# A change to a kernel

A Trainium2 kernel in raw Bass. Each change is traced through the code before it is run; then its result is given, and at the end why.

## The inputs

From the reference program:

~~~python
kernel_name = 'mk_lm_tower_d1_tok_ids1024_r4_8f4f24'
~~~

The reference program's inputs, by name, type and shape:

~~~text
x: int32 [16, 512]
L0_tok_emb: float32 [8000, 256]
L0_attn_key: float32 [512, 2, 256]
L0_attn_value: float32 [512, 2, 256]
L0_attn_mag_q: float32 []
L0_attn_dir_q: float32 [256, 256]
L0_attn_A_q: float32 [8, 256]
L0_attn_B_q: float32 [256, 8]
L0_attn_bias_q: float32 [256]
L0_attn_mag_v: float32 []
L0_attn_dir_v: float32 [256, 256]
L0_attn_A_v: float32 [8, 256]
L0_attn_B_v: float32 [256, 8]
L0_attn_bias_v: float32 [256]
L0_attn_k_w: float32 [256, 256]
L0_attn_k_b: float32 [256]
L0_attn_out_w: float32 [256, 256]
L0_attn_out_b: float32 [256]
L0_ffn_gw1: float32 [64, 256]
L0_ffn_gb1: float32 [64]
L0_ffn_gw2: float32 [8, 64]
L0_ffn_gb2: float32 [8]
L0_ffn_qWm: float32 [256, 256]
L0_ffn_qU: float32 [8, 256, 16]
L0_ffn_qS: float32 [8, 16]
L0_ffn_qV: float32 [8, 16, 256]
L0_ffn_qb: float32 [256]
L0_ffn_kWm: float32 [256, 256]
L0_ffn_kU: float32 [8, 256, 16]
L0_ffn_kS: float32 [8, 16]
L0_ffn_kV: float32 [8, 16, 256]
L0_ffn_kb: float32 [256]
L0_ffn_vWm: float32 [256, 256]
L0_ffn_vU: float32 [8, 256, 16]
L0_ffn_vS: float32 [8, 16]
L0_ffn_vV: float32 [8, 16, 256]
L0_ffn_vb: float32 [256]
L0_ffn_oWm: float32 [256, 256]
L0_ffn_oU: float32 [8, 256, 16]
L0_ffn_oS: float32 [8, 16]
L0_ffn_oV: float32 [8, 16, 256]
L0_ffn_ob: float32 [256]
~~~

## The kernel

This version passes the check below. Parts that the changes do not touch are left out, as marked.

~~~python
from contextlib import ExitStack
import numpy as np
import concourse.bass as bass
from concourse import mybir
F32, BF16, I32, U32 = mybir.dt.float32, mybir.dt.bfloat16, mybir.dt.int32, mybir.dt.uint32
ALU, ACT, AX = mybir.AluOpType, mybir.ActivationFunctionType, mybir.AxisListType
P = 128
BATCH, SEQ, D = 16, 512, 256
HEADS, HD = 16, 16
EXPERTS, RANK, GATE_H = 8, 16, 64
DORA_R = 8
TOK = 512
NT = TOK // P
ITEMS = BATCH * SEQ // TOK
KC = D // P
GROUPS, GH = 4, 4
SPLIT = 96
MASK0, MAX0, KALL = 96, 104, 106
SCALE = HD ** -0.5
EPS = 1e-5
FAR = 2.0 ** 40
PARTS = dict(q=(0, 0, 0, 1, 1, 2), k=(2, 0, 1, 0, 1, 0))
ROOT_STEPS = 12
NPROB = 8
def have(m):
    return 0 <= m < ITEMS
def weave(a, b):
    keyed = [((i + 0.5) / len(x), j, i, tok) for j, x in enumerate((a, b)) for i, tok in enumerate(x)]
    return [tok for _, _, _, tok in sorted(keyed, key=lambda e: e[:3])]
class Phase:
    def __init__(self, second):
        self.second = second
        self.blocks = 16 if second else 4
        self.steps = self.blocks // 4
        self.bank_of = dict(x="T", m="T", q0="A", k0="B", ct1="A", o0="B", o1="A", wo="B", q1="A", k1="B",
                            ct0="B", v0="A", v1="B", t0="A", t1="B", wq="A", wk="B", wv="A", pl="B")
        self.chain = dict(ms=1, x=1) if second else dict(ms=1, x=1, pns=2, lns=2, nm=1)
        self.use, self.chained = {}, {}
        count = {"T": 0, "A": 0, "B": 0}
        links = 0
        for n in range(-1, ITEMS + 1):
            for tok in self.tokens(n):
                kind, m, x = tok
                if kind in self.bank_of:
                    count[self.bank_of[kind]] += 1
                    self.use[kind, m, x] = count[self.bank_of[kind]]
                if kind == "M" and x[1] == self.blocks - 1:
                    self.chained["ms", m, x[0]] = links
                    links += self.chain["ms"]
                elif kind in self.chain:
                    self.chained[kind, m, x] = links
                    links += self.chain[kind]
    def roots(self, n):
        return [] if self.second else [("nm", n, i) for i in range(ROOT_STEPS)]
    def first_work(self, n, g):
        items, late, roots = [], [], self.roots(n)
        if g == 0:
            if have(n + 1) and n >= 1:
                items.append(("sw", n + 1, 0))
            items.append(("vc", n, 3))
            if n >= 1:
                items += [("ct1", n - 1, 0), ("o0", n - 1, 0), ("o1", n - 1, 0), ("lns", n - 1, 0)]
                late.append(("st", n - 1, 0))
            if have(n + 2):
                late.append(("pa", n + 2, 0))
        if g == 1:
            if have(n + 1):
                items += [("q1", n + 1, 0), ("k1", n + 1, 0), ("qm", n + 1, 1), ("km", n + 1, 1)]
            items = weave(items, ([("pns", n + 2, 0)] if have(n + 2) else []) + roots[:3])
        if g == 2:
            if have(n + 1):
                items += [("sw", n + 1, 1), ("v0", n + 1, 0), ("v1", n + 1, 0)]
            items = weave(items, roots[3:]) + ([("pna", n + 2, 0)] if have(n + 2) else [])
            late += [("rs", n, 0)] + ([("ps", n + 2, 0)] if have(n + 2) else [])
            if have(n + 3):
                late.append(("prep", n + 3, 0))
            late.append(("rb", n, 0))
        if g == 3:
            items.append(("ct0", n, 0))
            if n >= 1:
                items.append(("lna", n - 1, 0))
            if have(n + 2):
                items += [("t0", n + 2, 0), ("t1", n + 2, 0)]
            if n >= 1:
                items.append(("pl", n - 1, 0))
                late.append(("s2", n - 1, 0))
            if have(n + 2):
                items += [(x, n + 2, 0) for x in ("q0", "k0", "qm", "km")]
            if have(n + 1):
                late += [("vc", n + 1, i) for i in range(3)]
            if have(n + 3):
                late.append(("pg", n + 3, 0))
        return items, late
    def second_work(self, n, g):
        items, late = [], []
        if g == 0:
            items.append(("vc", n, 3))
            if have(n + 1):
                items += [(x, n + 1, 0) for x in ("q0", "k0", "qm", "km")]
                late.append(("sw", n + 1, 0))
            if have(n + 2):
                items.insert(0, ("prep", n + 2, 0))
        if g == 1:
            if n >= 1:
                items += [("ct1", n - 1, 0), ("o0", n - 1, 0), ("o1", n - 1, 0)]
                late.append(("st", n - 1, 0))
            items.append(("wo", n, 0))
        if g == 2:
            items.append(("rs", n, 0))
            if have(n + 1):
                items += [("q1", n + 1, 0), ("k1", n + 1, 0), ("qm", n + 1, 1), ("km", n + 1, 1)]
                late.append(("sw", n + 1, 1))
            late.append(("rb", n, 0))
        if g == 3:
            items.append(("ct0", n, 0))
            if have(n + 1):
                items += [("v0", n + 1, 0), ("v1", n + 1, 0)]
                late += [("vc", n + 1, i) for i in range(3)]
            if have(n + 2):
                items += [(x, n + 2, 0) for x in ("t0", "t1", "wq", "wk", "wv")]
        return items, late
    def tokens(self, n):
        if n == -1:
            prepare = lambda m: ([(x, m, 0) for x in ("prep", "pg", "pa", "ps", "pns")] + self.roots(m - 2)
                                 + [(x, m, 0) for x in ("pna", "t0", "t1")]
                                 + [(x, m, 0) for x in ("wq", "wk", "wv") if self.second])
            half = lambda m, c: [(f"q{c}", m, 0), (f"k{c}", m, 0), ("qm", m, c), ("km", m, c), ("sw", m, c)]
            out = prepare(0) + half(0, 0) + half(0, 1) + [("sr", 0, 0), ("sr", 0, 1), ("v0", 0, 0), ("v1", 0, 0)]
            out += [("vc", 0, 0), ("vc", 0, 1), ("vc", 0, 2), ("sr", 0, 2)] + prepare(1)
            if not self.second:
                out += half(1, 0) + [("prep", 2, 0), ("pg", 2, 0)]
            out += [("M", 0, (g, k)) for g in range(2) for k in range(self.blocks)]
            return out + [("m", 0, 0), ("md", 0, 0)]
        if n == ITEMS:
            out = [("pv", n - 1, (3, self.steps - 1)), ("x", n - 1, 3), ("ct1", n - 1, 0), ("o0", n - 1, 0), ("o1", n - 1, 0)]
            if not self.second:
                out += [("lns", n - 1, 0)] + self.roots(n) + [("lna", n - 1, 0), ("pl", n - 1, 0)]
            return out + [("st", n - 1, 0), ("s2", n - 1, 0)]
        out = []
        for g in range(GROUPS):
            ahead = lambda d: (n + (g + d) // 4, (g + d) % 4)
            before = (n, g - 1) if g else (n - 1, 3)
            started = [tok for tok in [("sr", *ahead(3)), ("md", *ahead(1))] if have(tok[1])]
            more, late = self.second_work(n, g) if self.second else self.first_work(n, g)
            turned = [("x", *before)] if have(before[0]) else []
            items = started + more[:1] + turned + more[1:]
            done = 0
            for k in range(self.blocks):
                out.append(("s", n, (g, k)))
                if k % 4 == 1:
                    step = g * self.steps + k // 4 - 1
                    if step >= 0:
                        out.append(("pv", n, (step // self.steps, step % self.steps)))
                    elif n > 0:
                        out.append(("pv", n - 1, (3, self.steps - 1)))
                if have(ahead(2)[0]):
                    out.append(("M", ahead(2)[0], (ahead(2)[1], k)))
                if k == 0 and have(ahead(1)[0]):
                    out.append(("m", *ahead(1)))
                if k >= 1:
                    upto = (k * len(items)) // (self.blocks - 1)
                    out += items[done:upto]
                    done = upto
            out += late
        return out
    def run(self, engine, handlers):
        def emit(template, reg):
            for kind, m, x in self.tokens(template):
                if kind not in handlers:
                    continue
                if reg is None:
                    value = lambda f, m=m: f(m)
                    item = m
                else:
                    def value(f, m=m):
                        a, b = f(m), f(m + 1)
                        assert a > 0 and f(m + ITEMS - 6) == a + (b - a) * (ITEMS - 6), kind
                        return reg * (b - a) + (a - 2 * (b - a)) if b != a else a
                    item = reg + (m - 2) if m != 2 else reg
                if isinstance(x, tuple):
                    handlers[kind](item, value, *x)
                else:
                    handlers[kind](item, value, x)
# ... lines 184 to 190 left out
def tower(nc, ctx, io, out):
    sb = lambda name, shape, dt: ctx.enter_context(nc.sbuf_tensor(name, shape, dt))
    ps = lambda name: ctx.enter_context(nc.psum_tensor(name, [P, 512], F32))
    sem = lambda name: ctx.enter_context(nc.semaphore(name))
    dram = lambda name, shape, dt: nc.dram_tensor(name, shape, dt, kind="Internal").ap()
# ... lines 196 to 216 left out
    W = {a: sb(f"w_{a}", [P, KC, D], F32) for a in "qkvo"}
# ... lines 218 to 245 left out
    def rsqrt_steps(eng, dst, var, tmp, y):
        magic = tmp.bitcast(I32)
        steps = [lambda: eng.tensor_scalar(magic, var.bitcast(I32), 1, None, ALU.logical_shift_right),
                 lambda: eng.tensor_scalar(y.bitcast(I32), magic, -1.0, float(0x5F3759DF), ALU.mult, ALU.add)]
        for i in range(3):
            to = dst if i == 2 else y
            steps += [lambda: eng.tensor_tensor(tmp, y, y, ALU.mult),
                      lambda: eng.scalar_tensor_tensor(out=tmp, in0=tmp, scalar=-0.5, in1=var, op0=ALU.mult, op1=ALU.mult),
                      lambda to=to: eng.scalar_tensor_tensor(out=to, in0=tmp, scalar=1.5, in1=y, op0=ALU.add, op1=ALU.mult)]
        return steps
    s_late = sem("su_late_loads")
    def setup():
# ... lines 258 to 268 left out
        with nc.Block() as block:
            @block.sync
            def _(sp):
                half = lambda w: w.rearrange("(c p) o -> p c o", p=P)
                loads = [(ident[:], io["c_ident"]), (mask_f[:], io["c_mask"])]
                for i, a in enumerate("qv"):
                    loads += [(A_t[a][:], io[f"a_A_{a}"]), (Bt_t[a][:], io[f"a_B_{a}T"]), (W[a][:], half(io[f"a_dir_{a}T"]))]
                    loads.append((mag[:, i:i + 1], io[f"a_mag_{a}"].to_broadcast([P, 1])))
                loads += [(W["k"][:], half(io["a_k_wT"])), (W["o"][:], half(io["a_out_wT"])), (mean_sel[:], io["c_mean"])]
                later = []
                for f, to in (("a", loads), ("f", later)):
                    for a in "qk":
                        to.append((bias_col[f, a][:], io[f"{f}_b{a}"].rearrange("(c p) -> p c", p=P)))
                    for a in "vo":
                        to.append((bias_row[f, a][:], io[f"{f}_b{a}"].rearrange("(a c) -> a c", a=1).to_broadcast([P, D])))
                for i, a in enumerate("qkvo"):
                    later += [(main[a][:], half(io[f"f_{a}WmT"])), (vall[a][:], io[f"f_{a}V"]), (uall[a][:], io[f"f_{a}UT"])]
                    later.append((sall[:, i:i + 1], io[f"f_{a}S"]))
                with nc.allow_non_contiguous_dma(reason="a few hundred bytes of biases"):
                    for to, of in loads:
# ... lines 289 to 301 left out
            def _(pool):
                nc.gpsimd.memset(kstack[MASK0:P], 1.0).then_inc(s_fill, 1)
# ... lines 304 to 306 left out
                def link(ins):
                    links[0] += 1
                    ins.then_inc(s_chain, 1)
                    dve.wait_ge(s_chain, links[0])
# ... lines 311 to 337 left out
            def _(pe):
                pe.wait_ge(s_w, setup.loads)
                for i, a in enumerate("qv"):
                    for c in range(KC):
                        last = nc.tensor.matmul(sc[i][:, c * D:(c + 1) * D], A_t[a][:, c * P:(c + 1) * P], Bt_t[a][:],
                                                start=True, stop=True)
                last.then_inc(s_pe, 1)
                pe.wait_ge(s_set, 2)
                nc.tensor.matmul(mx[0][:, 0:2], ones[:], ssum[:], start=True, stop=True).then_inc(s_pe, 1)
    def attention(second):
        ph = Phase(second)
        NB = ph.blocks
        pre = "f_" if second else "a_"
        fam = "f" if second else "a"
        s = {x: sem(pre + x) for x in (
            "score_ready", "exp_done", "max_ready", "max_done", "max_split", "pv_done", "ctx_copied",
            "qk_high", "qk_rest", "qk_parts", "v_copied", "chain", "xn_ready", "res_ready", "hout_ready",
            "hnew_ready", "uc_ready", "coef_ready", "waits_done", "pe_added")}
        free = {b: sem(f"{pre}bank{b}_free") for b in bank}
# ... lines 357 to 363 left out
        use = lambda kind, x=0: (lambda m: ph.use[kind, m, x])
        uc_order = [(kind[1], m) for n in range(-1, ITEMS + 1) for kind, m, _ in ph.tokens(n) if kind in ("wq", "wk", "wv", "wo")]
        uc_count = lambda m, a: uc_order.index((a, m)) + 1
        def hold(eng, semaphore, count):
            eng.wait_ge(semaphore, count)
            if not isinstance(count, int):
                eng.sem_inc(s["waits_done"])
        def before_use(eng, value, kind, x=0):
            first = value(lambda m: ph.use[kind, m, x] - 1)
            if not (isinstance(first, int) and first == 0):
                eng.wait_ge(free[ph.bank_of[kind]], value(lambda m: ph.use[kind, m, x] - 1))
        def wait_bank(eng, value, kind, x=0):
            eng.wait_ge(ready[ph.bank_of[kind]], value(use(kind, x)))
        with nc.Block() as block:
            @block.tensor
            def _(pe):
                mm = nc.tensor.matmul
                def read_out(value, kind, *operands):
                    for x in operands:
                        if ph.bank_of[x] != ph.bank_of[kind]:
                            pe.wait_ge(free[ph.bank_of[x]], value(use(x)))
                def score(m, value, g, k):
# ... lines 386 to 389 left out
                    block_no = lambda m: slot(m, g) * NB + k
                    if value(block_no) not in (0, 1) if isinstance(m, int) else True:
                        pe.wait_ge(s["exp_done"], value(lambda m: block_no(m) - 1))
                    to = sc[k % 2]
                    if second:
                        last = mm(to[:], kstack[0:KALL, g, j, t * P:(t + 1) * P], qstack[0:KALL, g, j, :], start=True, stop=True)
                    else:
                        for i in range(NT):
                            cols = slice(i * P, (i + 1) * P)
                            last = mm(to[:, cols], kstack[0:KALL, g, j, cols], qstack[0:KALL, g, j, cols], start=True, stop=True)
                    last.then_inc(s["score_ready"], 1)
                def maximum(m, value, g, k):
                    t, j = divmod(k, 4)
                    if k == 0:
                        pe.wait_ge(d_read[g], value(lambda m: 32 * (m + 1)))
                    block_no = lambda m: slot(m, g) * NB + k
                    if not isinstance(m, int) or block_no(m) > 1:
                        pe.wait_ge(s["max_done"], value(lambda m: block_no(m) - 1))
                    to = mx[k % 2]
                    if second:
                        last = mm(to[:], qstack[0:MAX0, g, j, t * P:(t + 1) * P], kstack[0:MAX0, g, j, :], start=True, stop=True)
                    else:
                        for i in range(NT):
                            cols = slice(i * P, (i + 1) * P)
                            last = mm(to[:, cols], qstack[0:MAX0, g, j, cols], kstack[0:MAX0, g, j, cols], start=True, stop=True)
                    last.then_inc(s["max_ready"], 1)
                def values(m, value, g, step):
                    first = lambda m: (slot(m, g) * ph.steps + step) * 4
                    pe.wait_ge(s["exp_done"], value(lambda m: first(m) + 4))
                    if step == 0:
                        pe.wait_ge(s["v_copied"], value(lambda m: slot(m, g) + 1))
                        if not isinstance(m, int) or slot(m, g) > 0:
                            pe.wait_ge(s["ctx_copied"], value(lambda m: slot(m, g)))
                    at = (g * ph.steps + step) * 4 % NPROB
                    for i in range(1 if second else NT):
                        for j in range(GH):
# ... lines 426 to 429 left out
                            else:
                                last = mm(ctxp[32 * j:32 * j + 32, cols], vp[:, i, h, :], prob[:, at + j, cols],
                                          start=True, stop=True)
                    last.then_inc(s["pv_done"], 1)
                def max_rows(m, value, g):
                    before_use(pe, value, "m", g)
                    pe.wait_ge(s["max_split"], value(lambda m: slot(m, g) + 1))
                    rows = bank["T"][0:2 * GH, :].bitcast(BF16)
                    for i in range(NT):
                        last = nc.tensor.transpose(rows[:, i * P:(i + 1) * P], mh[:, i, :, :].rearrange("p a j -> p (a j)"), identb[:])
                    last.then_inc(ready["T"], 1)
                def turn_context(m, value, g):
                    before_use(pe, value, "x", g)
                    pe.wait_ge(s["ctx_copied"], value(lambda m: slot(m, g) + 1))
                    for i in range(NT):
                        last = nc.tensor.transpose(bank["T"][:, i * P:(i + 1) * P], ctxS[:, i * P:(i + 1) * P], ident[:])
                    last.then_inc(ready["T"], 1)
                def turn_normal(c):
                    def f(m, value, _):
                        before_use(pe, value, f"ct{c}")
                        pe.wait_ge(free["T"], value(use("x", 2 * c + 1)))
                        to = bank[ph.bank_of[f"ct{c}"]]
                        for i in range(NT):
                            last = nc.tensor.transpose(to[:, i * P:(i + 1) * P], ctxn[:, i, c * P:(c + 1) * P], ident[:])
                        last.then_inc(ready[ph.bank_of[f"ct{c}"]], 1)
                    return f
                def turn_tokens(c):
                    def f(m, value, _):
                        before_use(pe, value, f"t{c}")
                        if second:
                            pe.wait_ge(d_x, value(lambda m: 16 * (m + 1)))
                        else:
                            pe.wait_ge(s["xn_ready"], value(lambda m: m + 1))
                        to = bank[ph.bank_of[f"t{c}"]]
                        for i in range(NT):
                            last = nc.tensor.transpose(to[:, i * P:(i + 1) * P], xn[:, i, c * P:(c + 1) * P], ident[:])
                        last.then_inc(ready[ph.bank_of[f"t{c}"]], 1)
                    return f
                def project_t(a, c):
                    def f(m, value, _):
                        before_use(pe, value, f"{a}{c}")
                        if c == 0:
                            read_out(value, f"{a}{c}", "t0", "t1", *(["w" + a] if second else []))
                        to = bank[ph.bank_of[f"{a}{c}"]]
                        for kc in range(KC):
                            last = mm(to[:], W[a][:, kc, c * P:(c + 1) * P], hnT[:, kc, :], start=(kc == 0), stop=(kc == KC - 1))
                        last.then_inc(ready[ph.bank_of[f"{a}{c}"]], 1)
                    return f
                def project(kind, a, half, src):
                    def f(m, value, _):
                        before_use(pe, value, kind)
                        if kind == "v0" and second:
                            read_out(value, kind, "wv")
                        if kind == "o0":
                            read_out(value, kind, "ct0", "ct1", *(["wo"] if second else []))
                        to = bank[ph.bank_of[kind]]
                        for i in (2 * half, 2 * half + 1):
                            for kc in range(KC):
                                last = mm(to[:, (i % 2) * D:(i % 2 + 1) * D], src[:, kc, i * P:(i + 1) * P], W[a][:, kc, :],
                                          start=(kc == 0), stop=(kc == KC - 1))
                        last.then_inc(ready[ph.bank_of[kind]], 1)
                    return f
                def experts(a):
                    def f(m, value, _):
                        before_use(pe, value, "w" + a)
                        pe.wait_ge(s["uc_ready"], value(lambda m: uc_count(m, a)))
                        to = bank[ph.bank_of["w" + a]]
                        for c in range(KC):
                            last = mm(to[:, c * D:(c + 1) * D], vall[a][:, c * P:(c + 1) * P], uc[a][:], start=True, stop=True)
                        last.then_inc(ready[ph.bank_of["w" + a]], 1)
                    return f
                def pool_tokens(m, value, _):
                    before_use(pe, value, "pl")
                    pe.wait_ge(s["hnew_ready"], value(lambda m: m + 1))
                    to = bank[ph.bank_of["pl"]]
                    for c in range(KC):
                        for i in range(NT):
                            last = mm(to[:, c * BATCH:(c + 1) * BATCH], hnew[:, i, c * P:(c + 1) * P], mean_sel[:],
                                      start=(i == 0), stop=(i == NT - 1))
                    last.then_inc(ready[ph.bank_of["pl"]], 1)
                ph.run(pe, dict(s=score, M=maximum, pv=values, m=max_rows, x=turn_context, ct0=turn_normal(0), ct1=turn_normal(1),
                                t0=turn_tokens(0), t1=turn_tokens(1), q0=project_t("q", 0), k0=project_t("k", 0),
                                q1=project_t("q", 1), k1=project_t("k", 1), v0=project("v0", "v", 0, hnT), v1=project("v1", "v", 1, hnT),
                                o0=project("o0", "o", 0, ctxT), o1=project("o1", "o", 1, ctxT), wq=experts("q"), wk=experts("k"),
                                wv=experts("v"), wo=experts("o"), pl=pool_tokens))
            @block.scalar
            def _(act):
                def exponent(m, value, g, k):
                    block_no = lambda m: slot(m, g) * NB + k
                    at = (g * NB + k) % NPROB
                    act.wait_ge(s["score_ready"], value(lambda m: block_no(m) + 1))
                    if k % 4 == 0 and (not isinstance(m, int) or block_no(m) >= NPROB):
                        act.wait_ge(s["pv_done"], value(lambda m: block_no(m) // 4 - 1))
                    nc.scalar.activation(prob[:, at, :], sc[k % 2][:], ACT.Exp, scale=SCALE).then_inc(s["exp_done"], 1)
                def copy_context(m, value, g, step):
                    if step != ph.steps - 1:
                        return
                    act.wait_ge(s["pv_done"], value(lambda m: (slot(m, g) + 1) * ph.steps))
                    if not isinstance(m, int) or slot(m, g) > 0:
                        act.wait_ge(ready["T"], value(lambda m: ph.use["x", m, g - 1] if g else ph.use["x", m - 1, 3]))
                    nc.scalar.copy(ctxS[:], ctxp[:]).then_inc(s["ctx_copied"], 1)
                def high_part(a, c):
                    def f(m, value, _):
                        wait_bank(act, value, f"{a}{c}")
                        if not isinstance(m, int) or m > 0:
                            act.wait_ge(d_write[c], value(lambda m: 96 * m))
                        nc.scalar.activation(part[a, c, 0][:], bank[ph.bank_of[f"{a}{c}"]][:], ACT.Identity,
                                             bias=bias_col[fam, a][:, c:c + 1]).then_inc(s["qk_high"], 1)
                    return f
                def max_rows(m, value, g):
                    hold(act, free["T"], value(use("m", g)))
                    for a in range(2):
                        act.dma_start(qstack[MAX0 + a:MAX0 + a + 1, g], mrow[a * GH:(a + 1) * GH, :]).then_inc(d_max[g], 16)
                def middle_part(a):
                    def f(m, value, c):
                        act.wait_ge(free[ph.bank_of[f"{a}{c}"]], value(use(f"{a}{c}")))
                        nc.scalar.copy(part[a, c, 1][:], rest[a][:]).then_inc(s["qk_rest"], 1)
                    return f
                def copy_bank(kind, to):
                    def f(m, value, _):
                        wait_bank(act, value, kind)
                        if kind == "ct0" and (not isinstance(m, int) or m > 0):
                            act.wait_ge(ready[ph.bank_of["o1"]], value(lambda m: ph.use["o1", m - 1, 0]))
                        nc.scalar.copy(to, bank[ph.bank_of[kind]][:]).then_inc(free[ph.bank_of[kind]], 1)
                    return f
                ph.run(act, dict(s=exponent, md=max_rows, pv=copy_context, q0=high_part("q", 0), k0=high_part("k", 0), q1=high_part("q", 1),
                                 k1=high_part("k", 1), qm=middle_part("q"), km=middle_part("k"), t0=copy_bank("t0", hnT[:, 0, :]), t1=copy_bank("t1", hnT[:, 1, :]),
                                 ct0=copy_bank("ct0", ctxT[:, 0, :]), ct1=copy_bank("ct1", ctxT[:, 1, :])))
            piece = {"q0": 1, "k0": 2, "q1": 3, "k1": 4}
            @block.vector
            def _(dve):
                def linker(value, key):
                    done = [0]
                    def link(ins):
                        done[0] += 1
                        ins.then_inc(s["chain"], 1)
                        k = done[0]
                        hold(dve, s["chain"], value(lambda m: ph.chained[key[0], m, key[1]] + k))
                    return link, done
                def maximum(m, value, g, k):
                    t, j = divmod(k, 4)
                    block_no = lambda m: slot(m, g) * NB + k
                    if k == 0 and (not isinstance(m, int) or slot(m, g) > 0):
                        dve.wait_ge(s["max_split"], value(lambda m: slot(m, g)))
                    dve.wait_ge(s["max_ready"], value(lambda m: block_no(m) + 1))
                    if second:
                        ins = nc.vector.tensor_reduce(mf[:, t, j:j + 1], mx[k % 2][:], AX.X, ALU.max, negate=True)
                    else:
                        ins = nc.vector.tensor_reduce(mf[:, :, j], mx[k % 2][:].rearrange("p (i q) -> p i q", i=NT), AX.X, ALU.max, negate=True)
                    ins.then_inc(s["max_done"], 1)
                    if k == NB - 1:
                        link, done = linker(value, ("ms", g))
                        dve.wait_ge(s["max_done"], value(lambda m: block_no(m) + 1))
                        if not isinstance(m, int) or slot(m, g) > 0:
                            dve.wait_ge(ready["T"], value(lambda m: ph.use["m", m, g - 1] if g else ph.use["m", m - 1, 3]))
                        link(nc.vector.tensor_copy(mh[:, :, 0, :], mf[:]))
                        nc.vector.tensor_tensor(mh[:, :, 1, :], mf[:], mh[:, :, 0, :], ALU.subtract).then_inc(s["max_split"], 1)
                        assert done[0] == ph.chain["ms"]
                def max_rows(m, value, g):
                    wait_bank(dve, value, "m", g)
                    if not isinstance(m, int) or slot(m, g) > 0:
                        dve.wait_ge(d_max[(g - 1) % 4], value(lambda m: 32 * (m + 1 if g else m)))
                    nc.vector.tensor_copy(mrow[:], bank["T"][0:2 * GH, :].bitcast(BF16)[:, 0:TOK]).then_inc(free["T"], 1)
                def normalise(m, value, g):
                    link, done = linker(value, ("x", g))
                    wait_bank(dve, value, "x", g)
                    heads = bank["T"][:].rearrange("p (i j e) -> p i j e", i=NT, j=GH)
                    link(nc.vector.reciprocal(rden[:], heads[:, :, :, HD]))
                    if not isinstance(m, int) or m > 0:
                        dve.wait_ge(ready[ph.bank_of[f"ct{g // 2}"]], value(lambda m: ph.use[f"ct{g // 2}", m - 1, 0]))
                    to = ctxn[:, :, g * 64:(g + 1) * 64].rearrange("p i (j e) -> p i j e", j=GH)
                    for i in range(NT):
                        last = nc.vector.tensor_tensor(to[:, i], heads[:, i, :, 0:HD],
                                                       rden[:, i, :].unsqueeze(2).to_broadcast([P, GH, HD]), ALU.mult)
                    last.then_inc(free["T"], 1)
                def rest_part(a, c):
                    kind = f"{a}{c}"
                    def f(m, value, _):
                        dve.wait_ge(s["qk_high"], value(lambda m: 4 * m + piece[kind]))
                        if not isinstance(m, int) or c or m > 0:
                            dve.wait_ge(s["qk_parts"], value(lambda m: 4 * m + piece[kind] - 2))
                        nc.vector.scalar_tensor_tensor(out=rest[a][:], in0=bank[ph.bank_of[kind]][:], scalar=bias_col[fam, a][:, c:c + 1],
                                                       in1=part[a, c, 0][:], op0=ALU.add, op1=ALU.subtract).then_inc(free[ph.bank_of[kind]], 1)
                    return f
                def take_values(kind, half):
                    def f(m, value, _):
                        wait_bank(dve, value, kind)
                        if half == 0 and (not isinstance(m, int) or m > 0):
                            dve.wait_ge(s["v_copied"], value(lambda m: 4 * m))
                        nc.vector.tensor_tensor(vs[:, 2 * half:2 * half + 2, :], bank[ph.bank_of[kind]][:].rearrange("p (i o) -> p i o", i=2),
                                                bias_row[fam, "v"][:].unsqueeze(1).to_broadcast([P, 2, D]), ALU.add).then_inc(free[ph.bank_of[kind]], 1)
                    return f
                def add_residual(kind, half):
                    def f(m, value, _):
                        wait_bank(dve, value, kind)
                        if half == 0:
                            dve.wait_ge(s["res_ready"], value(lambda m: m + 1))
                            if not isinstance(m, int) or m > 0:
                                dve.wait_ge(d_out, value(lambda m: 16 * m))
                        nc.vector.tensor_tensor(hout[:, 2 * half:2 * half + 2, :], bank[ph.bank_of[kind]][:].rearrange("p (i o) -> p i o", i=2),
                                                res[:, 2 * half:2 * half + 2, :], ALU.add).then_inc(free[ph.bank_of[kind]], 1)
                    return f
                def experts(a):
                    kind = "w" + a
                    def f(m, value, _):
                        wait_bank(dve, value, kind)
                        nc.vector.tensor_tensor(W[a][:], bank[ph.bank_of[kind]][:].rearrange("p (c o) -> p c o", c=KC),
                                                main[a][:], ALU.add).then_inc(free[ph.bank_of[kind]], 1)
                    return f
                def statistics(kind, src, at):
                    def f(m, value, _):
                        link, done = linker(value, (kind + "s", 0))
                        if kind == "pn":
                            dve.wait_ge(s["pe_added"], value(lambda m: m + 1))
                        else:
                            dve.wait_ge(free[ph.bank_of["o1"]], value(use("o1")))
                            dve.wait_ge(free[ph.bank_of["o0"]], value(use("o0")))
                        for i in range(NT):
                            ins = nc.vector.bn_stats(stats[kind][:, i, :], src[:, i, :])
                        link(ins)
                        for i in range(NT):
                            ins = nc.vector.bn_aggr(aggr[:, at + i, :], stats[kind][:, i, :])
                        ins.then_inc(s["chain"], 1)
                    return f
                def inverse_root(n, value, i):
                    dve.wait_ge(s["chain"], value(lambda n: ph.chained["nm", n, i - 1] + 1 if i else ph.chained["nm", n, 0]))
                    var = root[:, 3, :]
                    steps = [lambda: nc.vector.tensor_scalar(var, aggr[:, :, 1], EPS, None, ALU.add)]
                    steps += rsqrt_steps(nc.vector, root[:, 0, :], var, root[:, 1, :], root[:, 2, :])
                    assert len(steps) == ROOT_STEPS
                    steps[i]().then_inc(s["chain"], 1)
                def normalise_rows(kind, src, dst, at, done_sem):
                    def f(m, value, _):
                        back = 2 if kind == "pn" else -1
                        dve.wait_ge(s["chain"], value(lambda m: ph.chained["nm", m - back, ROOT_STEPS - 1] + 1))
                        if kind == "pn":
                            if not isinstance(m, int) or m > 0:
                                dve.wait_ge(ready[ph.bank_of["t1"]], value(lambda m: ph.use["t1", m - 1, 0]))
                        elif not isinstance(m, int) or m > 0:
                            dve.wait_ge(d_out2, value(lambda m: 16 * m))
                            dve.wait_ge(ready[ph.bank_of["pl"]], value(lambda m: ph.use["pl", m - 1, 0]))
                        for i in range(NT):
                            ins = nc.vector.tensor_scalar(dst[:, i, :], src[:, i, :], aggr[:, at + i, 0:1], root[:, 0, at + i:at + i + 1],
                                                          ALU.subtract, ALU.mult)
                        ins.then_inc(done_sem, 1)
                    return f
                def pool_tokens(m, value, _):
                    wait_bank(dve, value, "pl")
                    nc.vector.tensor_tensor(pooled[:].rearrange("p c b -> p (c b)"), bank[ph.bank_of["pl"]][:, 0:KC * BATCH],
                                            pooled[:].rearrange("p c b -> p (c b)"), ALU.add).then_inc(free[ph.bank_of["pl"]], 1)
                h = dict(M=maximum, m=max_rows, x=normalise, q0=rest_part("q", 0), k0=rest_part("k", 0), q1=rest_part("q", 1),
                         k1=rest_part("k", 1), v0=take_values("v0", 0), v1=take_values("v1", 1), o0=add_residual("o0", 0),
                         o1=add_residual("o1", 1), wq=experts("q"), wk=experts("k"), wv=experts("v"), wo=experts("o"), pl=pool_tokens)
                if not second:
                    h |= dict(pns=statistics("pn", emb_t, 0), pna=normalise_rows("pn", emb_t, xn, 0, s["xn_ready"]),
                              lns=statistics("ln", hout, NT), lna=normalise_rows("ln", hout, hnew, NT, s["hnew_ready"]),
                              nm=inverse_root)
                ph.run(dve, h)
            @block.gpsimd
            def _(pool):
                def low_part(a):
                    def f(m, value, c):
                        hold(pool, s["qk_rest"], value(lambda m: 4 * m + piece[f"{a}{c}"]))
                        nc.gpsimd.tensor_tensor(part[a, c, 2][:], rest[a][:], part[a, c, 1][:], ALU.subtract).then_inc(s["qk_parts"], 1)
                    return f
                def copy_values(m, value, g):
                    hold(pool, free[ph.bank_of["v1"]], value(use("v1")))
                    if not isinstance(m, int) or m > 0:
                        hold(pool, s["pv_done"], value(lambda m: (slot(m - 1, g) + 1) * ph.steps))
                    for i in range(NT):
                        ins = nc.gpsimd.tensor_copy(vp[:, i, g * GH:(g + 1) * GH, 0:HD],
                                                    vs[:, i, g * 64:(g + 1) * 64].rearrange("p (j e) -> p j e", j=GH))
                    ins.then_inc(s["v_copied"], 1)
                def residual_bias(m, value, _):
                    hold(pool, d_res, value(lambda m: 16 * (m + 1)))
                    nc.gpsimd.tensor_tensor(res[:], res[:], bias_row[fam, "o"][:].unsqueeze(1).to_broadcast([P, NT, D]), ALU.add).then_inc(s["res_ready"], 1)
                def scale_factor(a):
                    def f(m, value, _):
                        if value(lambda m: uc_count(m, a)) != 1 if isinstance(m, int) else True:
                            if not isinstance(m, int) or m > 0:
                                hold(pool, ready[ph.bank_of["w" + a]], value(lambda m: ph.use["w" + a, m - 1, 0]))
                        i = "qkvo".index(a)
                        nc.gpsimd.tensor_copy(coef_b[a][:], coef[:, bass.ds(m, 1), i:i + 1].rearrange("p b x -> p (b x)")).then_inc(s["coef_ready"], 1)
                        hold(pool, s["coef_ready"], value(lambda m: uc_count(m, a)))
                        nc.gpsimd.tensor_scalar(uc[a][:], uall[a][:], coef_b[a][:, 0:1], None, ALU.mult).then_inc(s["uc_ready"], 1)
                    return f
                def embed(m, value, _):
                    hold(pool, d_idx, value(lambda m: 16 * (m + 1)))
                    if not isinstance(m, int) or m > 0:
                        hold(pool, s["xn_ready"], value(lambda m: m))
                        hold(pool, d_h0, value(lambda m: 16 * m))
                    for i in range(NT):
                        pool.indirect_dma_start(out=emb_t[:, i, :], out_offset=None, in_=io["emb"],
                                                in_offset=bass.IndirectOffsetOnAxis(ap=idx_t[:, i:i + 1], axis=0)).then_inc(d_x, 16)
                def add_positions(m, value, _):
                    hold(pool, d_x, value(lambda m: 64 * (m + 1)))
                    hold(pool, d_pe, value(lambda m: 16 * (m + 1)))
                    nc.gpsimd.tensor_tensor(emb_t[:], emb_t[:], pe_t[:], ALU.add).then_inc(s["pe_added"], 1)
                h = dict(qm=low_part("q"), km=low_part("k"), vc=copy_values,
                         rb=residual_bias)
                if second:
                    h |= {"w" + a: scale_factor(a) for a in "qkvo"}
                else:
                    h |= dict(pg=embed, pa=add_positions)
                ph.run(pool, h)
            @block.sync
            def _(sp):
                def write_stack(m, value, c):
                    hold(sp, s["qk_parts"], value(lambda m: 4 * m + 2 * c + 2))
                    if not isinstance(m, int) or m > 0:
                        for g in (2 * c, 2 * c + 1):
                            hold(sp, d_read[g], value(lambda m: 32 * m))
                    for a in "qk":
                        for i in range(3):
                            first, times = PARTS[a].index(i), PARTS[a].count(i)
                            step = PARTS[a].index(i, first + 1) - first if times > 1 else 1
                            rows = stack_dram[a][c, :, first:first + (times - 1) * step + 1:step, :]
                            sp.dma_start(rows, part[a, c, i][:].unsqueeze(1).to_broadcast([P, times, TOK])).then_inc(d_write[c], 16)
                def read_stack(m, value, g):
                    c, heads = g // 2, slice(4 * (g % 2), 4 * (g % 2) + 4)
                    hold(sp, d_write[c], value(lambda m: 96 * (m + 1)))
                    if not isinstance(m, int) or m > 0:
                        hold(sp, s["score_ready"], value(lambda m: (slot(m - 1, g) + 1) * NB))
                    for a, stack in (("k", kstack), ("q", qstack)):
                        rows = stack_dram[a][c].rearrange("(h e) r t -> (e r) h t", h=8)
                        sp.dma_start(stack[0:SPLIT, g], rows[:, heads, :]).then_inc(d_read[g], 16)
                def load_residual(m, value, _):
                    if not isinstance(m, int) or m > 0:
                        hold(sp, free[ph.bank_of["o1"]], value(lambda m: ph.use["o1", m - 1, 0]))
                    if second:
                        src = by_batch(h1_dram)
                    else:
                        src = h0_dram
                        hold(sp, d_h0, value(lambda m: 16 * (m + 1)))
                    sp.dma_start(res[:], src[m]).then_inc(d_res, 16)
                def prepare(m, value, _):
                    if second:
                        if not isinstance(m, int) or m > 0:
                            hold(sp, ready[ph.bank_of["t1"]], value(lambda m: ph.use["t1", m - 1, 0]))
                        sp.dma_start(xn[:], by_batch(xn_dram)[m]).then_inc(d_x, 16)
                        return
                    if not isinstance(m, int) or m > 0:
                        hold(sp, d_x, value(lambda m: 64 * m))
                        hold(sp, s["pe_added"], value(lambda m: m))
                    sp.dma_start(idx_t[:], io["tokens"][m]).then_inc(d_idx, 16)
                    sp.dma_start(pe_t[:], io["c_pe"][m]).then_inc(d_pe, 16)
                def store_embedded(m, value, _):
                    hold(sp, s["pe_added"], value(lambda m: m + 1))
                    sp.dma_start(h0_dram[m], emb_t[:]).then_inc(d_h0, 16)
                def store(m, value, _):
                    hold(sp, free[ph.bank_of["o1"]], value(use("o1")))
                    hold(sp, free[ph.bank_of["o0"]], value(use("o0")))
                    if second:
                        sp.dma_start(out[m].rearrange("(i p) c -> p i c", p=P), hout[:]).then_inc(d_out, 16)
                    else:
                        sp.dma_start(by_item(h1_dram)[m], hout[:]).then_inc(d_out, 16)
                def store_normalised(m, value, _):
                        hold(sp, s["hnew_ready"], value(lambda m: m + 1))
                        sp.dma_start(by_item(xn_dram)[m], hnew[:]).then_inc(d_out2, 16)
                h = dict(sw=write_stack, sr=read_stack, rs=load_residual, prep=prepare, st=store)
                if not second:
                    h |= dict(ps=store_embedded, s2=store_normalised)
                ph.run(sp, h)
                hold(sp, d_out, 16 * ITEMS)
                if not second:
                    hold(sp, d_out2, 16 * ITEMS)
    def gating():
# ... lines 797 to 811 left out
        with nc.Block() as block:
            @block.sync
            def _(sp):
                loads = [(gw1[:], io["g_w1T"].rearrange("(c p) g -> p c g", p=P)), (gb1[:], io["g_b1"]), (gw2[:], io["g_w2T"]),
                         (gb2[:], io["g_b2"].to_broadcast([BATCH, EXPERTS])), (number[:], io["c_number"]), (spread[:], io["c_spread"])]
                for to, of in loads:
                    sp.dma_start(to, of).then_inc(s_l, 16)
                sp.wait_ge(s_late, setup.later)
                gating.loads = 16 * len(loads)
            @block.tensor
            def _(pe):
                pe.wait_ge(s_l, gating.loads)
                for c in range(KC):
                    last = nc.tensor.matmul(sc[0][0:GATE_H, 0:BATCH], gw1[:, c, :], pooled[:, c, :], start=(c == 0), stop=(c == KC - 1))
                last.then_inc(s_p, 1)
                pe.wait_ge(s_v, 1)
                nc.tensor.matmul(sc[1][0:BATCH, 0:EXPERTS], hid[:], gw2[:], start=True, stop=True).then_inc(s_p, 1)
                pe.wait_ge(s_v, 12)
                nc.tensor.transpose(mx[0][0:EXPERTS, 0:BATCH], gate[:, 0, :], ident[0:BATCH, 0:BATCH]).then_inc(s_p, 1)
                pe.wait_ge(s_v, 13)
                nc.tensor.matmul(mx[1][:, 0:BATCH], spread[:], gateT[:], start=True, stop=True).then_inc(s_p, 1)
            @block.scalar
            def _(act):
                act.wait_ge(s_v, 4)
                nc.scalar.activation(e2[:, 1:2], e2[:, 0:1], ACT.Exp).then_inc(s_a, 1)
            @block.vector
            def _(dve):
                v = nc.vector
                links = [0]
                def link(ins):
                    links[0] += 1
                    ins.then_inc(s_v, 1)
                    dve.wait_ge(s_v, links[0])
# ... lines 845 to 847 left out
                dve.wait_ge(s_p, 1)
                link(v.tensor_scalar(hid[:], sc[0][0:GATE_H, 0:BATCH], gb1[:, 0:1], 0.0, ALU.add, ALU.max))
                dve.wait_ge(s_p, 2)
                link(v.tensor_tensor(logit[:], sc[1][0:BATCH, 0:EXPERTS], gb2[:], ALU.add))
                link(v.max(top[:], logit[:]))
                link(v.tensor_tensor(e2[:, 0:1], top[:, 1:2], top[:, 0:1], ALU.subtract))
                link(v.max_index(topi[:], top[:], logit[:]))
# ... lines 855 to 867 left out
    setup()
    attention(False)
    gating()
    attention(True)
def positions():
    pos = np.arange(SEQ, dtype=np.float32)[:, None]
    i = np.arange(D)
    denom = np.power(np.float32(10000.0), (2 * (i // 2)).astype(np.float32) / np.float32(D), dtype=np.float32)
    angle = (pos / denom).astype(np.float32)
    return np.where(i % 2 == 0, np.sin(angle), np.cos(angle)).astype(np.float32)
def kernel(**inputs):
# ... lines 879 to 903 left out
    lay["c_mean"] = np.tile(np.eye(BATCH, dtype=np.float32) / SEQ, (P // BATCH, 1))
    lay["c_pe"] = np.repeat(positions(), BATCH, axis=0).reshape(ITEMS, NT, P, D).transpose(0, 2, 1, 3)
    lay["c_number"] = np.tile(np.arange(EXPERTS, dtype=np.float32), (BATCH, 1))
    lay["c_spread"] = np.repeat(np.eye(EXPERTS, dtype=np.float32), RANK, axis=1)
    nc = _bacc.Bacc("TRN2", target_bir_lowering=False, num_devices=1)
    arrays, io = {}, {}
    for name, v in lay.items():
        v = np.ascontiguousarray(v)
        arrays[f"in_{name}"] = v
        io[name] = nc.dram_tensor(f"in_{name}", v.shape, mybir.dt.from_np(v.dtype), kind="ExternalInput").ap()
    out = nc.dram_tensor("out_0", (BATCH, SEQ, D), F32, kind="ExternalOutput").ap()
# ... lines 915 to 919 left out
~~~

## The check

Each version is built for the chip and then run in the instruction-level simulator with its race detector on. The run must end, and the outputs must be finite and agree with the reference within bounds. A version can fail by a data race, a semaphore race, a deadlock, NaN or inf, wrong values, a read of memory that it has not written, or a refusal by the build. The simulator fills memory that was never written with NaN and refuses most reads of bytes that still belong to an earlier tile.

## Change 1, to the kernel above

~~~diff
--- before.py
+++ after.py
@@ -47,7 +47,8 @@
                 if kind == "M" and x[1] == self.blocks - 1:
                     self.chained["ms", m, x[0]] = links
                     links += self.chain["ms"]
-                elif kind in self.chain:
+                elif kind == "ux" or kind in self.chain and kind != "x":
+                    kind = kind.lstrip("u")
                     self.chained[kind, m, x] = links
                     links += self.chain[kind]
     def roots(self, n):
@@ -120,6 +121,21 @@
                 items += [(x, n + 2, 0) for x in ("t0", "t1", "wq", "wk", "wv")]
         return items, late
     def tokens(self, n):
+        out, pending = [], []
+        for tok in self.work(n):
+            kind = tok[0]
+            due = [p for p in pending if kind == "lns" or not have(n) or p[1] and kind not in ("pv", "M")
+                   or self.bank_of.get(kind) == self.bank_of[p[0][0]]]
+            upto = max([pending.index(p) + 1 for p in due], default=0)
+            out += [("u" + k, m, x) for (k, m, x), _ in pending[:upto]]
+            pending = pending[upto:]
+            if kind == "s":
+                pending = [(p, True) for p, _ in pending]
+            out.append(tok)
+            if kind in self.bank_of and kind not in ("t0", "t1", "ct0", "ct1"):
+                pending.append((tok, False))
+        return out + [("u" + k, m, x) for (k, m, x), _ in pending]
+    def work(self, n):
         if n == -1:
             prepare = lambda m: ([(x, m, 0) for x in ("prep", "pg", "pa", "ps", "pns")] + self.roots(m - 2)
                                  + [(x, m, 0) for x in ("pna", "t0", "t1")]
@@ -677,9 +693,10 @@
                     wait_bank(dve, value, "pl")
                     nc.vector.tensor_tensor(pooled[:].rearrange("p c b -> p (c b)"), bank[ph.bank_of["pl"]][:, 0:KC * BATCH],
                                             pooled[:].rearrange("p c b -> p (c b)"), ALU.add).then_inc(free[ph.bank_of["pl"]], 1)
-                h = dict(M=maximum, m=max_rows, x=normalise, q0=rest_part("q", 0), k0=rest_part("k", 0), q1=rest_part("q", 1),
-                         k1=rest_part("k", 1), v0=take_values("v0", 0), v1=take_values("v1", 1), o0=add_residual("o0", 0),
-                         o1=add_residual("o1", 1), wq=experts("q"), wk=experts("k"), wv=experts("v"), wo=experts("o"), pl=pool_tokens)
+                h = dict(M=maximum, um=max_rows, ux=normalise, uq0=rest_part("q", 0), uk0=rest_part("k", 0), uq1=rest_part("q", 1),
+                         uk1=rest_part("k", 1), uv0=take_values("v0", 0), uv1=take_values("v1", 1), uo0=add_residual("o0", 0),
+                         uo1=add_residual("o1", 1), uwq=experts("q"), uwk=experts("k"), uwv=experts("v"), uwo=experts("o"),
+                         upl=pool_tokens)
                 if not second:
                     h |= dict(pns=statistics("pn", emb_t, 0), pna=normalise_rows("pn", emb_t, xn, 0, s["xn_ready"]),
                               lns=statistics("ln", hout, NT), lna=normalise_rows("ln", hout, hnew, NT, s["hnew_ready"]),
~~~

### Trace

1. The diff, hunk by hunk.
   - `Phase.__init__`: the chain count of `x` is now taken at `ux`. It touches `self.chained` and the values that DVE waits for on `s["chain"]`.
   - `tokens`: it becomes a wrapper over `work`. It adds a `u` token after each bank user except t0, t1, ct0 and ct1, at a deferred place.
   - `work`: the old generator body, unchanged.
   - DVE handler table: the evacuations of banks T, A and B move from `m`, `x`, `q0`... to `um`, `ux`, `uq0`... PE and ACT keep the old names. `free["T"]`, `free["A"]` and `free["B"]` are now incremented from the later tokens.

2. Chain numbering. `kind.lstrip("u")` turns `ux` into `x`, and `kind in self.chain and kind != "x"` keeps `pns`, `lns` and `nm`. DVE now runs `normalise` at `ux`, so its link count is taken in the same order as DVE's own instructions. `inverse_root` waits for `chained["nm", n, i-1] + 1`, also numbered from the new list. The `u` names are not in `bank_of`, so `use` counts only the PE users. The bookkeeping closes.

3. Can two users of one bank be freed out of order? The clause `self.bank_of.get(kind) == self.bank_of[p[0][0]]` flushes a pending evacuation before the next token on that bank, t and ct tokens included. The flush takes a prefix, so order among the `u` tokens is kept. Before a bank's next write PE waits in `before_use` for use-1. This closes for order and for bank overlap.

4. When does a pending entry come out? An `s` token marks it True. The next token other than `pv` or `M` then flushes it. Before that mark the same bank, `lns`, `not have(n)` or the end of the item's list flushes it. So an item followed by others in the same k step can stay pending through the next `s` and `M`. Each consumer placed in that window has to be checked.

5. `um` and `md`. `m` is emitted at k=0 and no items come until k=1. `s` at k=1 sets the mark, and the first item there (`sr` or `md`) flushes `um`. ACT's `md` comes after `um`. At n=-1, `not have(n)` flushes before `md`. This closes.

6. `uq0` and `qm`. With `q0, k0, qm` in one k step, ACT reaches `qm` before `uq0` in the list and waits for `free["A"]`. DVE must first pass M(k+1), which needs PE's s(k+1) and M(k+1). PE's score waits for `exp_done` at block_no-1, which needs only exponents up to k-1, issued on ACT before `qm`. A `pv` between them needs blocks up to k-1 as well. PE is not held, DVE reaches `uq0`, and ACT resumes. This window closes.

7. Which PE tokens wait for a DVE evacuation on a different bank? `turn_normal(c)` has `pe.wait_ge(free["T"], value(use("x", 2 * c + 1)))`. For c=0 the token sits in group 3 and needs `ux` of group 1. That has already been flushed by the T user `m` of group 3. ct0 closes.

8. For c=1 the wait is for `ux` of (n-1, 3), and in phase one both `x` and `ct1` sit in group 0 of item n. Phase one has `blocks` = 4. At n=1, g=0 the lists are:
   - `started` = sr(1,3), md(1,1).
   - `more` = sw(2,0), vc(1,3), ct1(0), o0(0), o1(0), lns(0).
   - `turned` = x(0,3).
   - `items` = sr, md, sw, x, vc, ct1, o0, o1, lns, nine entries.

   `upto = (k * 9) // 3` gives 3, 6, 9. So k=1 emits sr, md, sw; k=2 emits x, vc, ct1; k=3 emits o0, o1, lns.

9. The wrapper on that piece:
   - `x` is appended as (x, False).
   - `vc`: mark False, no bank, nothing due.
   - `ct1`: bank A against bank T, mark False, n=1 valid, kind not `lns`. Nothing is due, so `ct1` is appended with `ux` still pending.
   - `s` (k=3): the due test runs before marking, so nothing comes out, then the mark becomes True.
   - `M` (k=3): excluded by `kind not in ("pv", "M")`.
   - `o0`: flushes `ux`.

   The list is x, vc, ct1, s(3), M(3), ux, o0.

10. Semaphore values. T users up to here: m(0,0)=1, m(0,1)=2, m(0,2)=3, x(0,0)=4, m(0,3)=5, x(0,1)=6, m(1,0)=7, x(0,2)=8, m(1,1)=9, x(0,3)=10. PE at ct1(0) waits for `free["T"]` >= 10. Only `max_rows` and `normalise` on DVE increment that semaphore, once each per use, so it stands at 9 until `ux(0,3)`.

11. Can DVE reach `ux` first? Before it in DVE's stream stands M(3) of item 1, group 2, whose first wait without a doubt is `dve.wait_ge(s["max_ready"], value(lambda m: block_no(m) + 1))`. That increment is `last.then_inc(s["max_ready"], 1)` in PE's `maximum` for the same block, and PE issues it after ct1. The definition of `slot` is left out, but both sides use the same count for that block. Could PE pass the ct1 wait? A `wait_ge` in PE's own stream holds what follows it. The Trainium skill on the tensor engine says matmuls start and complete in program order and that only weight loads are pulled ahead, so M(3) cannot overtake. PE waits for DVE and DVE waits for PE: a closed cycle.

12. Could the steady-state emission change this? The left-out lines of `run` choose how items are emitted, but each engine takes its handlers from the same `tokens` list, and middle items have the same nine entries. Item 1 or any middle item meets the same cycle.

13. Remaining places. `lns` waits on DVE for `free` of o1 and o0, both its own evacuations, and the `kind == "lns"` clause flushes them. Pool's `vc` and SP's `st` wait for DVE results but hold neither PE nor DVE inside the window. `read_out` for q0 waits on ACT copies of t0 and t1, and for o0 on ct0 and ct1, which are not deferred. Moving the evacuations later removes none of their waits, and no unordered access was found before item 1.

14. Weighing. The only fault found is the cycle at ct1(0) in phase one, and it holds on every schedule: `ux(0,3)` stands behind M(3) on DVE, M(3) stands behind ct1 on PE, and ct1 needs `ux(0,3)`. Nothing before that point shows a race or a wrong value. The forecast is a hang in the first attention phase, early in item 1.

Verdict before the run: it deadlocks (chance of passing: 3 in 100).

### Result

The version deadlocked.

~~~text
DeadlockException: Deadlock detected!
simulate(): machine quiescent with 37 timeline(s) still parked — deadlock:
  core 0 I-2635: parked on SemWait { wait: SyncWait { sync_type: semaphore, id: 132, ant_name: Some("a_bankA_ready"), wait_mode: sem_ge_imm, wait_value: Some(11), wait_reg: None }, receive_overhead_ns: 8 }
  core 0 I-3415: parked on SemWait { wait: SyncWait { sync_type: semaphore, id: 110, ant_name: Some("a_max_ready"), wait_mode: sem_ge_imm, wait_value: Some(28), wait_reg: None }, receive_overhead_ns: 7 }
  core 0 I-4595: parked on SemWait { wait: SyncWait { sync_type: semaphore, id: 116, ant_name: Some("a_qk_rest"), wait_mode: sem_ge_imm, wait_value: Some(11), wait_reg: None }, receive_overhead_ns: 35 }
  core 0 I-4917: parked on SemWait { wait: SyncWait { sync_type: semaphore, id: 129, ant_name: Some("a_bankA_free"), wait_mode: sem_ge_imm, wait_value: Some(12), wait_reg: None }, receive_overhead_ns: 0 }
[cut]
~~~

## Trying a fix

Steps 9 to 11 found it. I-3415 is DVE at M(1, 2, 3), wanting `a_max_ready` 28; ACT wants `a_bankA_ready` 11, item 0's ct1. PE's own line is cut. The `due` test must release `ux` before ct1, PE's only wait on a later evacuation.

~~~diff
--- before.py
+++ after.py
@@ -125,5 +125,5 @@
         for tok in self.work(n):
             kind = tok[0]
-            due = [p for p in pending if kind == "lns" or not have(n) or p[1] and kind not in ("pv", "M")
+            due = [p for p in pending if kind in ("lns", "ct1") or not have(n) or p[1] and kind not in ("pv", "M")
                    or self.bank_of.get(kind) == self.bank_of[p[0][0]]]
             upto = max([pending.index(p) + 1 for p in due], default=0)
~~~

Now `ux` precedes ct1 and M(3) in the list, so DVE raises `free["T"]` to 10 using only earlier PE work. Counts on bank T stay the same, and the chain numbers are taken from the same new list. ct0 already finds its `ux` flushed. ACT's qm and Pool's vc may still precede their evacuations, but hold no PE token needed there. The left-out waits of `score` are the main remaining risk. Chance of passing: 88 in 100.

The patched version passed the check.

The pass confirms that releasing `ux` at ct1 ends the cycle and that no further fault showed in the simulator; the patched version was not run on a chip. The patch cures the fault. In phase one the only entry still pending at ct1 is `ux` of the last group, and in phase two none is, so all that it gives up is delaying that evacuation past ct1. The other deferrals stay, and the printed lines show no other place to mend.

## Why change 1 failed

The deciding rule comes from the code: each engine handles its tokens in list order, and a `wait_ge` holds everything behind it in that engine's stream. If what raises the count of every wait stands earlier in the list, no cycle can form. Before the change `x=normalise` ran at `x`, ahead of ct1. The two streams wait on each other whatever the timing, so a chip would hang too; not run there.

The trace in hindsight. The forecast was right. Steps 8 to 11 decided it, and they hold. Step 7 is false in "That has already been flushed by the T user `m` of group 3": in item 0 of phase one, x(0,1) is placed at k=1 of group 2 and the first item at k=2 of that group flushes its `ux`; the conclusion for ct0 stands. Step 5 is false for phase two in "the first item there (sr or md) flushes `um`": with 16 blocks and fewer than 15 items no item comes at k=1, and the `s` at k=2 flushes `um`; `md` still follows it. Step 6 is false in "DVE must first pass M(k+1)": q0, k0 and qm share a k step only at k=3 of group 3 in phase one, where the end of the item's list puts out `uq0` before any further `s` or `M`; its conclusion stands. Step 13 overstates `read_out`, which skips an operand on the same bank: q0 waits there only for t1 and o0 only for ct1, and `before_use` covers t0 and ct0. Step 11 leaves `slot` open, but the printed count agrees with 4m+g. Step 13 names no second fault, and the patched version, which passed, showed none.

To carry over. When a generator defers one engine's evacuations past other tokens, check every token whose handler waits, directly or through another engine, for one of those evacuations, and ask whether the evacuating engine must first wait for work that the waiting engine issues later.
